# A change to a kernel

A Trainium2 kernel in raw Bass. Each change is traced through the code before it is run; then its result is given, and at the end why.

## The inputs

From the reference program:

~~~python
kernel_name = 'mk_metaformer_d2_conv_nchw128_r2_4f5443'
~~~

The reference program's inputs, by name, type and shape:

~~~text
x: float32 [16, 64, 36, 100]
L0_conv_w_d: float32 [64, 64, 1, 9]
L0_conv_w_u: float32 [64, 64, 1, 9]
L0_conv_w_r: float32 [64, 64, 9, 1]
L0_conv_w_l: float32 [64, 64, 9, 1]
L0_ffn_gate_w: float32 [32, 64]
L0_ffn_gate_b: float32 [32]
L0_ffn_weight1: float32 [32, 65, 256]
L0_ffn_weight2: float32 [32, 257, 64]
L1_conv_w_d: float32 [64, 64, 1, 9]
L1_conv_w_u: float32 [64, 64, 1, 9]
L1_conv_w_r: float32 [64, 64, 9, 1]
L1_conv_w_l: float32 [64, 64, 9, 1]
L1_ffn_W: float32 [64, 64]
L1_ffn_V: float32 [64, 64]
L1_ffn_gamma: float32 [64]
L1_ffn_beta: float32 [64]
~~~

## The kernel

This version passes the check below. Parts that the changes do not touch are left out, as marked.

~~~python
import concourse.bass as bass
from concourse import mybir
from contextlib import ExitStack
B, C, H, W = 16, 64, 36, 100
HB = B // 2
S = H * W
HP, WP = H // 2, W // 2
SLOT = S // 2
HALF = (HB + 1) * SLOT
KT = 9
OFFS = (0, -2, -1, 1, 2)
NO = len(OFFS)
CH_ROWS = 4
CH = CH_ROWS * W
NCH = H // CH_ROWS
RING = 3
E, D1, HID, D2, TOPK = 32, C + 1, 256, 257, 8
NG = 4
TC = 120
NTC = S // TC
SEG = 30
BODY = 4
EPS_C, EPS_T, EPS_BN = 1e-6, 1e-5, 1e-5
GONE = -3e38
def metaformer(nc, x, conv_w, gate_w, gate_b, weight1, weight2, rnn_w, rnn_v, gamma, beta, out, t_dram, x1_dram, x2_dram):
    fp32 = mybir.dt.float32
    ALU = mybir.AluOpType
    ACT = mybir.ActivationFunctionType
    ds = bass.ds
    with ExitStack() as ctx:
        def sb(name, shape):
            return ctx.enter_context(nc.sbuf_tensor(name, shape, fp32))
        def sem(name):
            return ctx.enter_context(nc.semaphore(name))
        img = sb("img", [128, 2 * HALF])
        xl = sb("xl", [128, 2 * S])
        ring = sb("ring", [128, RING * CH])
        sums = sb("sums", [128, RING * CH])
        sq = sb("sq", [128, 2 * CH])
        rstd = sb("rstd", [128, CH])
        pick = sb("pick", [128, 254])
        spread = sb("spread", [128, 5 * 128])
        taps = sb("taps", [128, 4 * NO * 128])
        tt = sums[0:TC, 0:2 * 384]
        pooled = sb("pooled", [D1, B * E])
        ident = sb("ident", [128, 128])
        centre = sb("centre", [128, 128])
        average = sq[:, 0:128]
        gate = sb("gate", [128, 2 * 128])
        gbias = sb("gbias", [128, 1])
        top8 = sb("top8", [128, TOPK])
        stat = sb("stat", [128, 8])
        lhg = sb("lhg", [128, 2 * 128])
        graw = sb("graw", [E, C])
        vt = sb("vt", [65, 64])
        wraw_r = sb("wraw_r", [64, 128])
        wbd = sb("wbd", [128, 128])
        gb = sb("gb", [64, 2])
        bns = sb("bns", [128, NG * 2 * NCH * 6])
        bnm = sb("bnm", [128, 16])
        fold = sb("fold", [128, 128])
        warm = sb("warm", [1, 1])
        eps = sb("eps", [128, 5])
        ones = sb("ones", [1, B])
        PS = [ctx.enter_context(nc.psum_tensor(f"ps{i}", [128, 512], fp32)) for i in range(8)]
        def half(buf, h):
            return buf[h * 64:(h + 1) * 64]
        wraw = xl[:, 0:2 * C * KT]
        wt = xl[0:64, 2 * C * KT:2 * C * KT + 2 * KT * 128].rearrange("p (a k s o) -> p a k s o", a=2, k=KT, s=2)
        hidden = xl[:, S + 1024:S + 2048]
        outt = xl[0:64, S + 2048:S + 2560]
        yb = xl[0:65, 0:BODY * SEG * B].rearrange("p (s b t) -> p s b t", s=BODY, b=B)
        x2b = xl[0:64, 1920:3840].rearrange("p (b t) -> p b t", b=B)
        ob = xl[0:64, 3840:5760].rearrange("p (b t) -> p b t", b=B)
        wsc = [xl[:, 5760 + h * 64:5824 + h * 64] for h in range(2)]
        wrow = xl[0:64, 5888:5952]
        slots = img[:, :].rearrange("p (z b t) -> p z b t", z=2, b=HB + 1)
        lh = slots[:, 0, 1, 0:2 * NG * 128]
        def w1_at(e):
            z, b = [(0, 1), (0, 3), (0, 5), (0, 7), (0, 8)][e // 7]
            return slots[0:D1, z, b, (e % 7) * HID:(e % 7 + 1) * HID]
        def w2_at(c, e):
            return slots[:, 1, 1 + 2 * (2 * c + e // 16), (e % 16) * C:(e % 16 + 1) * C]
        def b2_at(e, n=1):
            if e < 16:
                return slots[0:1, 1, 8, e * C:(e + n) * C]
            return xl[0:1, S + 2560 + (e - 16) * C:S + 2560 + (e - 16 + n) * C]
        setup_dma, consts, gate_t, gate_ready = sem("setup_dma"), sem("consts"), sem("gate_t"), sem("gate_ready")
        centre_ready, pick_ready, spread_ready = sem("centre_ready"), sem("pick_ready"), sem("spread_ready")
        wdma, wtr, wcp, taps_ready = ([sem(f"{n}{l}") for l in range(2)] for n in ("wdma", "wtr", "wcp", "taps_ready"))
        class Norm:
            def __init__(self, n):
# ... lines 93 to 96 left out
                self.centred = sem(f"{n}_centred")
                self.squared = sem(f"{n}_squared")
                self.var = sem(f"{n}_var")
                self.kept = sem(f"{n}_kept")
                self.std = sem(f"{n}_std")
                self.rstd = sem(f"{n}_rstd")
                self.spread = sem(f"{n}_spread")
                self.normed = sem(f"{n}_normed")
                self.mixed = sem(f"{n}_mixed")
                self.taken = sem(f"{n}_taken")
        ln = [Norm(f"ln{i}") for i in range(4)]
        state = [[sem(f"state{l}_{h}") for h in range(2)] for l in range(2)]
        conv = [[sem(f"conv{l}_{h}") for h in range(2)] for l in range(2)]
        relaid = [[sem(f"relaid{l}_{h}") for h in range(2)] for l in range(2)]
        top_max, top_found, exp_done, replaced, inverse, kept_top, prob_ready = (
            sem(n) for n in ("top_max", "top_found", "exp_done", "replaced", "inverse", "kept_top", "prob_ready"))
        prob_saved = sem("prob_saved")
        transposed, pool_mm, pool_read = sem("transposed"), sem("pool_mm"), sem("pool_read")
        tt_ready = [sem(f"tt_ready{j}") for j in range(2)]
        ew_dma, hid_mm, hid_act, eo_mm, outt_ready, lh_zero, lh_tr, lh_ready, lhg_ready = (
            sem(n) for n in ("ew_dma", "hid_mm", "hid_act", "eo_mm", "outt_ready", "lh_zero", "lh_tr", "lh_ready", "lhg_ready"))
        rdma, rnn_t, rnn_w_ready, bn_pe, bn_dve, bn_step, rnn_ready = (
            sem(n) for n in ("rdma", "rnn_t", "rnn_w_ready", "bn_pe", "bn_dve", "bn_step", "rnn_ready"))
        bn_std = sem("bn_std")
        pool_done = sem("pool_done")
# ... lines 122 to 124 left out
        STEPS = [H - 1, H - 2, W - 1, W - 2]
        LINES0 = [1, H, 2 * H - 1, 2 * H + W - 2]
        STEPS0 = [0, H - 1, 2 * H - 3, 2 * H + W - 4]
        LINES = 2 * H + 2 * W - 4
        assert LINES == LINES0[3] + STEPS[3]
        def nat(t):
            v = t if len(t.shape) == 3 else t.rearrange("b c h w -> b c (h w)")
            return v.rearrange("(h b) c t -> h c b t", h=2)
        def nat_all(t):
            return t.rearrange("b c t -> c b t")
        def rows_view(p, h):
            return img[p[0]:p[1], h * HALF:(h + 1) * HALF].rearrange("p (b r j) -> p b r j", r=H, j=WP)
        def cols_view(p, h):
            return img[p[0]:p[1], h * HALF:(h + 1) * HALF].rearrange("p (b r j) -> p b r j", r=W, j=HP)
        LOW, HIGH, ALL = (0, 64), (64, 128), (0, 128)
        SIDE = (LOW, HIGH)
        def shape_of(k):
            rows = k < 2
            view, n, pairs = (rows_view, H, WP) if rows else (cols_view, W, HP)
            if k % 2 == 0:
                return view, int(rows), (lambda s: s), (lambda s: s + 1), pairs
            return view, int(rows), (lambda s: s * -1 + (n - 1)), (lambda s: s * -1 + (n - 2)), pairs
        SRC = [nat(x), nat(x), nat(t_dram), nat(x1_dram)]
        DST = [None, nat(t_dram), nat(x1_dram), nat(x2_dram)]
        EPS = [EPS_C, EPS_T, EPS_C, EPS_T]
        N2 = 2 * NCH
        PER = N2 // RING
        def unit(i, g, v):
            return 2 * g + v if i != 2 else g * -2 + (HB - 1 - v)
        def stat_rows(n):
            return n % 4, 2 * (n // 4)
        def token_pieces(k):
            a, b = k * CH, (k + 1) * CH
            if b <= SLOT:
                return [(0, 0, a, CH)]
            if a >= SLOT:
                return [(0, 1, a - SLOT, CH)]
            return [(0, 0, a, SLOT - a), (SLOT - a, 1, 0, b - SLOT)]
        def slot_tokens(z, b, a, m):
            return slots[:, z, ds(b, 1), a:a + m].rearrange("p b t -> p (b t)")
        def whole(b):
            return slots[:, :, ds(b, 1), :].rearrange("p z b t -> p z (b t)")
        spare = slots[:, :, HB, :]
        def own(eng):
            eng.sem_inc(passed, 1)
        NIT = S // (BODY * SEG)
        HIT = NIT // 2
        block = ctx.enter_context(nc.Block())
        def sp_norm(sp, i, meanwhile=None):
            st = ln[i]
            def turn(g, meanwhile=None):
                units = [sp.snap(unit(i, g, v)) if not isinstance(g, int) else unit(i, g, v) for v in range(2)]
                def chunk(t, n):
                    v, k = n // NCH, n % NCH
                    return t[:, :, ds(units[v], 1), k * CH:(k + 1) * CH].rearrange("h c b t -> h c (b t)")
                def place(buf, n):
                    r = n % RING
                    return buf[:, r * CH:(r + 1) * CH]
# ... lines 183 to 202 left out
            if meanwhile:
                turn(NG - 1, meanwhile)
        def load_w1(sp, part):
            z, b = [(0, 1), (0, 3), (0, 5), (0, 7), (0, 8)][part]
            e0 = 7 * part
            n = min(7, E - e0)
            sp.dma_start(slots[0:D1, z, b, 0:n * HID].rearrange("p (e h) -> p e h", e=n),
                         weight1[e0:e0 + n].rearrange("e d h -> d e h")).then_inc(ew_dma, 16)
        def load_w2(sp, part):
            c, e0 = part // 2, 16 * (part % 2)
            sp.dma_start(slots[:, 1, 1 + 2 * part, 0:16 * C].rearrange("p (e o) -> p e o", e=16),
                         weight2[e0:e0 + 16, c * 128:(c + 1) * 128, :].rearrange("e p o -> p e o")).then_inc(ew_dma, 16)
        def early_weights(sp):
            sp.wait_ge(ln[1].copied, 2 * NG)
            for part in range(1, 4):
                load_w1(sp, part)
                load_w2(sp, part)
            sp.wait_ge(prob_ready, 2 * NG)
            load_w1(sp, 0)
            load_w2(sp, 0)
        def sp_taps(sp, l):
            for q in range(4):
                sp.dma_start(half(wraw, q % 2)[:, (q // 2) * C * KT:(q // 2 + 1) * C * KT],
                             conv_w[4 * l + q].rearrange("o i a b -> o (i a b)")).then_inc(wdma[l], 16)
        @block.sync
        def _(sp):
# ... lines 229 to 237 left out
            sp_norm(sp, 1, meanwhile=lambda: early_weights(sp))
            sp.wait_ge(pool_read, NG)
            sp.wait_ge(prob_saved, NG)
            load_w1(sp, 4)
            for e0 in (0, 16):
# ... lines 243 to 248 left out
            with sp.Fori(0, NIT) as i:
                sp.dma_start(x2b, nat_all(x2_dram)[:, :, ds(i * (BODY * SEG), BODY * SEG)]).then_inc(x2_in, 16)
                sp.wait_ge(added, i * BODY + 2 * BODY)
                sp.dma_start(nat_all(out.rearrange("b c h w -> b c (h w)"))[:, :, ds(i * (BODY * SEG), BODY * SEG)],
# ... lines 253 to 255 left out
        def _(pool):
            done = [0]
            def alone(ins):
                done[0] += 1
                ins.then_inc(pool_done, 1)
                pool.wait_ge(pool_done, done[0])
            for buf, value in ((ident, 0.0), (average, 0.0), (fold, 0.0), (gate, 0.0), (wbd, 0.0), (taps, 0.0), (ones, 1.0),
# ... lines 263 to 291 left out
            pool.wait_ge(lh_ready, 1)
            pool.tensor_copy(lhg[:, :], lh[:, (NG - 1) * 256:NG * 256]).then_inc(lhg_ready, 1)
            with pool.Fori(0, NG - 1) as g:
                pool.wait_ge(ln[2].summed, g * N2 + N2)
                own(pool)
                pool.tensor_copy(lhg[:, :], lh[:, ds(g * -256 + (NG - 2) * 256, 256)]).then_inc(lhg_ready, 1)
        def pe_taps(pe, l):
            pe.wait_ge(wdma[l], 64)
            wk = wraw.rearrange("p (a i k) -> p a k i", a=2, k=KT)
            for a in range(2):
                for k in range(KT):
                    if a == 1 and k % 4 == 0:
                        pe.wait_ge(wcp[l], k // 4 + 1)
                    last = pe.transpose(PS[4 + k // 4][0:64, (k % 4) * 128:(k % 4 + 1) * 128], wk[:, a, k, :], ident[:, :])
                    if k % 4 == 3 or k == KT - 1:
                        last.then_inc(wtr[l], 1)
        def pe_norm(pe, i, before=None, after=None, ending=None):
            st = ln[i]
            source = sums if DST[i] is not None else ring
            with pe.Fori(0, NG) as g:
                for n in range(N2 + 2):
                    if n < N2:
                        r = n % RING
                        if before:
                            for m in ((0, 1) if n == 0 else (n + 1,)):
                                if m < N2:
                                    before(g, m)
                        if i == 0:
                            pe.wait_ge(st.loaded[r], 16 * (g * PER + (n // RING + 1)))
                        else:
                            pe.wait_ge(st.summed, g * N2 + (n + 1))
                        if n >= RING:
                            pe.wait_ge(st.kept, g * N2 + (n - RING + 1))
                        pe.matmul(PS[r][:, 0:CH], centre[:, :], source[:, r * CH:(r + 1) * CH], start=True, stop=True
                                  ).then_inc(st.centred, 1)
                    if n >= 2:
                        m = n - 2
                        q, p = stat_rows(m)
                        c0 = 126 - 32 * q - p
                        pe.wait_ge(st.squared, g * N2 + (m + 1))
                        pe.matmul(PS[3][:, 0:CH], pick[:, c0:c0 + 128], sq[:, (m % 2) * CH:(m % 2 + 1) * CH],
                                  start=(m == 0), stop=(m == N2 - 1)).then_inc(st.var, 1)
                pe.wait_ge(st.rstd, g + 1)
                for n in range(N2 + 2):
                    if n < N2:
                        q, p = stat_rows(n)
                        if n >= RING:
                            pe.wait_ge(st.normed, g * N2 + (n - RING + 1))
                        pe.matmul(PS[n % RING][:, 0:CH], spread[32 * q:32 * q + 32, p * 64:p * 64 + 128],
                                  rstd[32 * q:32 * q + 32, :], start=True, stop=True).then_inc(st.spread, 1)
                    if n >= 2 and after:
                        after(g, n - 2)
                pe.wait_ge(st.normed, g * N2 + N2)
                if ending:
                    ending(g)
                own(pe)
        def pe_sweep(pe, l, k):
            view, s0, src, _, pairs = shape_of(k)
            with pe.Fori(0, STEPS[k]) as s:
                at = pe.snap(src(s))
                for h in range(2):
                    acc = PS[h][:, 0:HB * pairs].rearrange("p (b j) -> p b j", b=HB)
                    v = view(ALL, h)
                    pe.wait_ge(state[l][h], s + LINES0[k])
                    for n, d in enumerate(OFFS):
                        lo, hi = max(0, -d), min(pairs, pairs - d)
                        last = pe.matmul(acc[:, :, lo:hi], taps[:, (k * NO + d + 2) * 128:(k * NO + d + 3) * 128],
                                         v[:, s0:s0 + HB, ds(at, 1), lo + d:hi + d].rearrange("p b r j -> p b (r j)"),
                                         start=(n == 0), stop=(n == NO - 1))
                    last.then_inc(conv[l][h], 1)
        def logits(pe, g, n):
            if n < NCH:
                return
            k = n - NCH
            if k >= 2:
                pe.wait_ge(ln[1].taken, g * NCH + (k - 1))
            pe.wait_ge(ln[1].normed, g * N2 + (n + 1))
            for v in range(2):
                last = pe.matmul(PS[5 + k % 2][:, 0:CH], gate[:, v * 128:(v + 1) * 128],
                                 xl[:, v * S + k * CH:v * S + (k + 1) * CH], start=(v == 0), stop=(v == 1))
            last.then_inc(ln[1].mixed, 1)
        def pooling(pe, g):
            for c in range(NTC + 1):
                if c in (0, NTC // 2):
                    pe.wait_ge(prob_ready, g * 2 + (c // (NTC // 2) + 1))
                    own(pe)
                if c < NTC:
                    bank = PS[5 + c % 2]
                    if c >= 2:
                        pe.wait_ge(tt_ready[c % 2], g * (NTC // 2) + c // 2)
                    pe.transpose(bank[0:TC, 0:128], slots[:, c // (NTC // 2), HB, (c % (NTC // 2)) * TC:(c % (NTC // 2) + 1) * TC], ident[:, :])
                    for v in range(2):
                        last = pe.transpose(bank[0:TC, 128 + v * 128:256 + v * 128],
# ... lines 385 to 395 left out
        def mixture(pe, g, n):
            v, k = n // NCH, n % NCH
            if n == 0:
                pe.wait_ge(lhg_ready, g + 1)
            if n >= 2:
                pe.wait_ge(ln[2].summed, g * N2 + (n - 1))
            for o, z, a, m in token_pieces(k):
                last = pe.matmul(PS[5 + n % 2][:, o:o + m], lhg[:, (1 - v) * 128:(2 - v) * 128],
                                 slot_tokens(z, (HB - 2) - 2 * g, a, m), start=True, stop=True)
            last.then_inc(ln[2].mixed, 1)
        def rnn_input(pe, g, n):
            v, k = n // NCH, n % NCH
            if n >= 2:
                pe.wait_ge(ln[3].taken, g * N2 + (n - 1))
            pe.wait_ge(ln[3].normed, g * N2 + (n + 1))
            for o, z, a, m in token_pieces(k):
                last = pe.matmul(PS[5 + n % 2][:, o:o + m], wbd[:, :], slot_tokens(z, 2 * g + v, a, m), start=True, stop=True)
            last.then_inc(ln[3].mixed, 1)
        def fill_input(pe, bank, h, z, t0, s, c0, w, first):
            acc = PS[bank][0:64, 0:SEG * B].rearrange("p (t b) -> p b t", b=B)
            images = img[:, :].rearrange("p (z n) -> p z n", z=2)[:, ds(z, 1), s * SEG:s * SEG + HB * SLOT]
            tok = images.rearrange("p z (b t) -> p (z b) t", b=HB)[:, :, ds(t0 + c0, w)]
            pe.matmul(acc[:, h * HB:(h + 1) * HB, c0:c0 + w], wsc[h], tok, start=first, stop=True, skip_group_check=True)
        @block.tensor
        def _(pe):
            pe.wait_ge(consts, 1)
            pe.wait_ge(setup_dma, 80)
            pe.transpose(PS[7][0:C, 0:E], graw[:, :], ident[0:E, 0:E]).then_inc(gate_t, 1)
            pe.wait_ge(rdma, 64)
            pe.wait_ge(gate_ready, 1)
            for a in range(2):
                last = pe.transpose(PS[7][0:64, 64 + a * 64:128 + a * 64], wraw_r[:, a * 64:(a + 1) * 64], ident[0:64, 0:64])
            last.then_inc(rnn_t, 1)
            pe_taps(pe, 0)
            pe.wait_ge(wcp[0], 6)
            pe.wait_ge(centre_ready, 1)
            pe.wait_ge(pick_ready, 1)
            pe.wait_ge(spread_ready, 1)
            pe_norm(pe, 0)
            pe.wait_ge(taps_ready[0], 1)
            for k in range(4):
                pe_sweep(pe, 0, k)
            pe.wait_ge(gate_ready, 1)
            pe_norm(pe, 1, after=lambda g, n: logits(pe, g, n), ending=lambda g: pooling(pe, g))
            pe.wait_ge(ew_dma, 16 * 11)
            pv = pooled[:, :].rearrange("p (b e) -> p e b", e=E)
            for e in range(E):
                for c in range(2):
                    last = pe.matmul(PS[e // 16][:, (e % 16) * 32 + c * 16:(e % 16) * 32 + (c + 1) * 16],
                                     w1_at(e)[:, c * 128:(c + 1) * 128], pv[:, e, :], start=True, stop=True)
                if e % 16 == 15:
                    last.then_inc(hid_mm, 1)
            eo = PS[2][0:64, :].rearrange("p (b e) -> p e b", e=E)
            for e in range(E):
                if e % 16 == 0:
                    pe.wait_ge(hid_act, e // 16 + 1)
                for c in range(2):
                    pe.matmul(eo[:, e, :], w2_at(c, e), hidden[:, e * 32 + c * 16:e * 32 + (c + 1) * 16],
                              start=(c == 0), stop=False)
                last = pe.matmul(eo[:, e, :], b2_at(e), ones[:, 0:B], start=False, stop=True)
            last.then_inc(eo_mm, 1)
            pe.wait_ge(outt_ready, 1)
            for g in range(NG):
                last = pe.transpose(PS[3][:, g * 64:(g + 1) * 64], outt[:, g * 128:(g + 1) * 128], ident[0:64, 0:64])
            last.then_inc(lh_tr, 1)
            pe_taps(pe, 1)
            pe.wait_ge(wcp[1], 6)
            pe_norm(pe, 2, before=lambda g, n: mixture(pe, g, n))
            pe.wait_ge(taps_ready[1], 1)
            for k in range(4):
                pe_sweep(pe, 1, k)
            pe.wait_ge(rnn_w_ready, 1)
            pe_norm(pe, 3, after=lambda g, n: rnn_input(pe, g, n))
            pe.wait_ge(bn_dve, 1)
            pe.matmul(PS[7][:, 0:1], fold[:, :], bnm[:, 0:1], start=True, stop=True).then_inc(bn_pe, 1)
            pe.wait_ge(bn_dve, 2)
            pe.matmul(PS[7][:, 2:3], fold[:, :], bnm[:, 3:4], start=True, stop=True).then_inc(bn_pe, 1)
            pe.wait_ge(bn_dve, 3)
            pe.transpose(PS[7][0:64, 64:128], wrow, ident[0:64, 0:64])
            pe.transpose(PS[7][0:1, 128:192], bnm[0:64, 8:9], ident[0:64, 0:64]).then_inc(bn_pe, 1)
            pe.wait_ge(rnn_ready, 1)
            with pe.Fori(0, 2) as z:
                for h in range(2):
                    fill_input(pe, 0, h, z, 0, 0, 0, SEG, h == 0)
                with pe.Fori(0, HIT) as j:
                    t0 = j * (BODY * SEG)
                    for s in range(BODY):
                        for t in range(SEG):
                            n = s * SEG + t
                            if n == 0:
                                pe.wait_ge(step_y, BODY * SEG)
                                pe.sem_clear(step_y)
                            else:
                                pe.wait_ge(step_y, n)
                            if t == 0:
                                pe.sem_inc(seg_done, 1)
                            prev = yb[:, s, :, t - 1] if t else yb[:, (s - 1) % BODY, :, SEG - 1]
                            for c in range(2):
                                last = pe.matmul(PS[s % 2][c * 32:(c + 1) * 32, t * B:(t + 1) * B], vt[:, c * 32:(c + 1) * 32],
                                                 prev, start=False, stop=True, skip_group_check=True)
                            last.then_inc(step_mm, 1)
                            if t < 20:
                                fill_input(pe, (s + 1) % 2, t // 10, z, t0, s + 1, (t % 10) * 3, 3, t == 0)
            pe.wait_ge(step_y, BODY * SEG)
            pe.sem_inc(seg_done, 1)
        def act_relayout(act, l):
            relayout(act, l, 1, lambda o, a: act.activation(o, a, ACT.Copy))
        def relayout(eng, l, h, move):
            eng.wait_ge(state[l][h], LINES0[2] - 1)
            eng.sem_inc(relaid[l][h], 1)
            with eng.Fori(0, HB) as b:
                eng.wait_ge(relaid[l][h], b + 1)
                own(eng)
                for hp in range(2):
                    for wp in range(2):
                        dst = cols_view(SIDE[hp], h)[:, ds(b, 1), wp::2, :].rearrange("p b w j -> p (b w) j")
                        src = rows_view(SIDE[wp], h)[:, ds(b + 1, 1), hp::2, :].rearrange("p b r j -> p j (b r)")
                        last = move(dst, src)
                last.then_inc(relaid[l][h], 1)
            eng.wait_ge(relaid[l][h], HB + 1)
            eng.sem_inc(state[l][h], 1)
        def act_norm(act, i, copy=False, ending=None):
            st = ln[i]
            ahead = copy and not ending
            def natural(g, v, piece):
                h, hp = piece // 2, piece % 2
                dst = half(xl, h)[:, v * S:(v + 1) * S].rearrange("p (r w) -> p r w", w=W)[:, hp::2, :]
                src = cols_view(SIDE[hp], h)[:, ds(unit(i, g, v), 1), :, :].rearrange("p b w j -> p j (b w)")
                ins = act.activation(dst, src, ACT.Copy)
                if piece == 3:
                    ins.then_inc(st.copied, 1)
            def first_pair(g):
                for piece in range(4):
                    natural(g, 0, piece)
            def turn(g, final=False):
                if copy and not ahead:
                    first_pair(g)
                for n in range(N2):
                    act.wait_ge(st.kept, g * N2 + (n + 1))
                    if n >= 2:
                        act.wait_ge(st.var, g * N2 + (n - 1))
                    act.activation(sq[:, (n % 2) * CH:(n % 2 + 1) * CH], xl[:, n * CH:(n + 1) * CH], ACT.Square
                                   ).then_inc(st.squared, 1)
                    if copy and n in (1, 3, 5, 7):
                        natural(g, 1, n // 2)
                act.wait_ge(st.var, g * N2 + N2)
                act.activation(rstd[:, :], PS[3][:, 0:CH], ACT.Sqrt, bias=eps[:, i:i + 1]).then_inc(st.std, 1)
                if ending:
                    ending(g)
                elif copy:
                    if not final:
                        act.wait_ge(st.normed, g * N2 + NCH)
                        own(act)
                        first_pair(g + 1)
                    act.wait_ge(st.normed, g * N2 + N2)
                    own(act)
            if ahead:
                first_pair(0)
                with act.Fori(0, NG - 1) as g:
                    turn(g)
                turn(NG - 1, final=True)
            else:
                with act.Fori(0, NG) as g:
                    turn(g)
        def take_logits(act, g, k):
            act.wait_ge(ln[1].mixed, g * NCH + (k + 1))
            for o, z, a, m in token_pieces(k):
                last = act.activation(spare[:, z, a:a + m], PS[5 + k % 2][:, o:o + m], ACT.Identity, bias=gbias[:, 0:1])
            last.then_inc(ln[1].taken, 1)
        def route(act, g):
            for k in range(NCH):
                take_logits(act, g, k)
            act.activation(warm[:, :], ones[0:1, 0:1], ACT.Exp)
            act.wait_ge(top_found, g + 1)
            own(act)
            act.activation(whole(2 * g), spare, ACT.Exp, bias=stat[:, 0:1], accum_out=stat[:, 1:2]).then_inc(exp_done, 1)
            sums_stored(act, g)
            for c in range(1, NTC, 2):
                take_transposed(act, g, c, lambda o, a: act.activation(o, a, ACT.Copy))
            act.wait_ge(pool_mm, g * NTC + NTC)
            for v in range(2):
                for h in range(2):
                    last = act.activation(pooled[0:C, ds(g * 128 + (2 * v + h) * E, E)],
                                          half(PS[v], h)[:, h * E:(h + 1) * E], ACT.Copy)
            last.then_inc(pool_read, 1)
            act.wait_ge(prob_saved, g + 1)
            own(act)
        def sums_stored(eng, g):
            for r in range(RING):
                eng.wait_ge(ln[1].stored[r], 16 * (g * PER + PER))
            own(eng)
        def take_transposed(eng, g, c, move):
            eng.wait_ge(transposed, g * NTC + (c + 1))
            if c >= 2:
                eng.wait_ge(pool_mm, g * NTC + (c - 1))
            move(tt[:, (c % 2) * 384:(c % 2 + 1) * 384], PS[5 + c % 2][0:TC, 0:384]).then_inc(tt_ready[c % 2], 1)
        @block.scalar
        def _(act):
            act.wait_ge(setup_dma, 80)
            act.wait_ge(consts, 1)
            act_norm(act, 0)
            act_relayout(act, 0)
            for h in range(2):
                act.wait_ge(state[0][h], LINES)
            act_norm(act, 1, copy=True, ending=lambda g: route(act, g))
            for j in range(2):
                act.wait_ge(hid_mm, j + 1)
                act.activation(hidden[:, j * 512:(j + 1) * 512], PS[j][:, :], ACT.Gelu).then_inc(hid_act, 1)
            act_norm(act, 2)
            act_relayout(act, 1)
            for h in range(2):
                act.wait_ge(state[1][h], LINES)
            act_norm(act, 3, copy=True)
            act.wait_ge(bn_pe, 2)
            act.activation(bnm[0:64, 4:5], PS[7][0:64, 2:3], ACT.Sqrt, bias=eps[0:64, 4:5]).then_inc(bn_std, 1)
            act.wait_ge(rnn_ready, 1)
            act.activation(warm[:, :], ones[0:1, 0:1], ACT.Sigmoid)
            with act.Fori(0, NIT) as i:
                for s in range(BODY):
                    act.wait_ge(added, i * BODY + (s + 1))
                    for t in range(SEG):
                        n = s * SEG + t
# ... lines 618 to 621 left out
        def dve_taps(dve, l):
            for a in range(2):
                for j, (k0, k1) in enumerate(((0, 4), (4, 8), (8, 9))):
                    dve.wait_ge(wtr[l], a * 3 + j + 1)
                    dve.tensor_copy(wt[:, a, k0:k1, :, :],
# ... lines 627 to 629 left out
            for q in range(4):
                for ip in range(2):
                    for op in range(2):
# ... lines 633 to 635 left out
                        last = dve.tensor_copy(dst[:, d0 + 2:d1 + 3, op, :], wt[:, q // 2, k0:k0 + 2 * (d1 - d0) + 1:2, q % 2, :])
            last.then_inc(taps_ready[l], 1)
            dve.wait_ge(taps_ready[l], 1)
        def dve_norm(dve, i, later=None, ending=None):
            st = ln[i]
            with dve.Fori(0, NG) as g:
                units = [dve.snap(unit(i, g, v) + 1) for v in range(2)]
                for n in range(N2 + 1):
                    if n < N2 and i > 0:
# ... lines 645 to 652 left out
                        else:
                            dve.wait_ge(st.copied, g * 2 + (v + 1))
                            add = xl[:, v * S + k * CH:v * S + (k + 1) * CH]
                        dve.tensor_tensor(sums[:, r * CH:(r + 1) * CH], add, rc, ALU.add).then_inc(st.summed, 1)
                    if n >= 1:
                        m = n - 1
                        dve.wait_ge(st.centred, g * N2 + (m + 1))
                        dve.tensor_copy(xl[:, m * CH:(m + 1) * CH], PS[m % RING][:, 0:CH]).then_inc(st.kept, 1)
                dve.wait_ge(st.std, g + 1)
                dve.reciprocal(rstd[:, :], rstd[:, :]).then_inc(st.rstd, 1)
                for n in range(N2 + 2):
                    if n < N2:
# ... lines 665 to 675 left out
                        else:
                            for o, z, a, c in token_pieces(k):
                                last = dve.tensor_tensor(slot_tokens(z, 2 * g + v, a, c), xc[:, o:o + c], rs[:, o:o + c], ALU.mult)
                        last.then_inc(st.normed, 1)
                    if n >= 2 and later:
                        later(g, n - 2)
                if ending:
                    ending(g)
        def dve_route(dve, g):
            dve.wait_ge(ln[1].taken, g * NCH + NCH)
            own(dve)
            dve.max(top8[:, :], spare).then_inc(top_max, 1)
            dve.wait_ge(top_max, g + 1)
            dve.tensor_scalar(stat[:, 0:1], top8[:, 0:1], -1.0, None, ALU.mult).then_inc(top_found, 1)
            other = slots[:, :, 1, :]
            dve.match_replace(other, top8[:, :], spare, GONE).then_inc(replaced, 1)
            dve.wait_ge(exp_done, g + 1)
            own(dve)
            dve.reciprocal(stat[:, 2:3], stat[:, 1:2]).then_inc(inverse, 1)
            dve.wait_ge(replaced, g + 1)
            own(dve)
            def keep_top(z):
                dve.scalar_tensor_tensor(out=spare[:, z], in0=other[:, z], scalar=GONE / 2, in1=whole(2 * g)[:, z],
                                         op0=ALU.is_lt, op1=ALU.mult).then_inc(kept_top, 1)
            def scale(z):
                dve.wait_ge(kept_top, g * 2 + (z + 1))
                if z == 0:
                    dve.wait_ge(inverse, g + 1)
                own(dve)
                dve.tensor_scalar(spare[:, z], spare[:, z], stat[:, 2:3], None, ALU.mult).then_inc(prob_ready, 1)
            keep_top(0)
            scale(0)
            sums_stored(dve, g)
            for c in range(0, NTC, 2):
                take_transposed(dve, g, c, lambda o, a: dve.tensor_copy(o, a))
                if c == 0:
                    keep_top(1)
                if c == 2:
                    scale(1)
        def dve_sweep(dve, l, k):
            view, s0, _, target, pairs = shape_of(k)
            with dve.Fori(0, STEPS[k]) as s:
                at = dve.snap(target(s))
                for h in range(2):
                    acc = PS[h][:, 0:HB * pairs].rearrange("p (b j) -> p b j", b=HB)
                    line = view(ALL, h)[:, s0:s0 + HB, ds(at, 1), :].rearrange("p b r j -> p b (r j)")
                    dve.wait_ge(conv[l][h], s + (STEPS0[k] + 1))
                    dve.scalar_tensor_tensor(out=line, in0=acc, scalar=0.0, in1=line, op0=ALU.max, op1=ALU.add
                                             ).then_inc(state[l][h], 1)
        def dve_layer(dve, l):
            dve.wait_ge(ln[2 * l].normed, NG * N2)
            for h in range(2):
                dve.sem_inc(state[l][h], 1)
            dve_sweep(dve, l, 0)
            dve_sweep(dve, l, 1)
            relayout(dve, l, 0, lambda o, a: dve.tensor_copy(o, a))
            dve_sweep(dve, l, 2)
            dve_sweep(dve, l, 3)
        def bn_take(dve, g, n):
            dve.wait_ge(ln[3].mixed, g * N2 + (n + 1))
            dve.bn_stats(bns[:, ds(g * (N2 * 6) + n * 6, 6)], PS[5 + n % 2][:, 0:CH]).then_inc(ln[3].taken, 1)
        @block.vector
        def _(dve):
            dve.wait_ge(consts, 1)
            dve.tensor_tensor(centre[:, :], ident[:, :], average[:, :], ALU.subtract).then_inc(centre_ready, 1)
            dve.wait_ge(gate_t, 1)
            for v in range(2):
                for h in range(2):
                    c0 = v * 128 + v * 64 + h * E
# ... lines 745 to 757 left out
            dve.wait_ge(lh_tr, 1)
            for g in range(NG):
                for v in range(2):
                    for h in range(2):
# ... lines 762 to 767 left out
            dve_norm(dve, 3, later=lambda g, n: bn_take(dve, g, n))
            def link(ins, n):
                ins.then_inc(bn_step, 1)
                dve.wait_ge(bn_step, n)
            dve.wait_ge(ln[3].taken, NG * N2)
            dve.bn_aggr(bnm[:, 0:2], bns[:, :]).then_inc(bn_dve, 1)
            dve.wait_ge(bn_pe, 1)
            link(dve.tensor_tensor(bnm[:, 2:3], bnm[:, 0:1], PS[7][:, 0:1], ALU.subtract), 1)
            dve.scalar_tensor_tensor(out=bnm[:, 3:4], in0=bnm[:, 2:3], scalar=bnm[:, 2:3], in1=bnm[:, 1:2],
                                     op0=ALU.mult, op1=ALU.add).then_inc(bn_dve, 1)
            dve.wait_ge(bn_std, 1)
            link(dve.reciprocal(bnm[0:64, 5:6], bnm[0:64, 4:5]), 2)
# ... lines 780 to 793 left out
            with dve.Fori(0, NIT) as i:
                dve.wait_ge(x2_in, i * 16 + 16)
                dve.wait_ge(out_st, i * 16 + 16)
                for s in range(BODY):
                    dve.wait_ge(seg_done, i * BODY + (s + 2))
                    dve.tensor_tensor(ob[:, :, s * SEG:(s + 1) * SEG], x2b[:, :, s * SEG:(s + 1) * SEG], yb[0:64, s, :, :],
                                      ALU.add).then_inc(added, 1)
_INS = ['x', 'L0_conv_w_d', 'L0_conv_w_u', 'L0_conv_w_r', 'L0_conv_w_l', 'L0_ffn_gate_w', 'L0_ffn_gate_b', 'L0_ffn_weight1',
        'L0_ffn_weight2', 'L1_conv_w_d', 'L1_conv_w_u', 'L1_conv_w_r', 'L1_conv_w_l', 'L1_ffn_W', 'L1_ffn_V', 'L1_ffn_gamma',
        'L1_ffn_beta']
_OUTS = [((B, C, H, W), 'float32')]
def kernel(**inputs):
# ... lines 806 to 811 left out
    for name in _INS:
        v = _np.ascontiguousarray(inputs[name])
        arrays[f"in_{name}_dram"] = v
        a[name] = nc.dram_tensor(f"in_{name}_dram", v.shape, _mybir.dt.from_np(v.dtype), kind="ExternalInput").ap()
    outs = [nc.dram_tensor(f"out_{i}_dram", shape, _mybir.dt.from_np(_np.dtype(dtype)), kind="ExternalOutput").ap()
            for i, (shape, dtype) in enumerate(_OUTS)]
    scratch = [nc.dram_tensor(f"{n}_dram", (B, C, S), _mybir.dt.float32, kind="Internal").ap() for n in ("t", "x1", "x2")]
# ... lines 819 to 824 left out
~~~

## The check

Each version is built for the chip and then run in the instruction-level simulator with its race detector on. The run must end, and the outputs must be finite and agree with the reference within bounds. A version can fail by a data race, a semaphore race, a deadlock, NaN or inf, wrong values, a read of memory that it has not written, or a refusal by the build. The simulator fills memory that was never written with NaN and refuses most reads of bytes that still belong to an earlier tile.

## Change 1, to the kernel above

~~~diff
--- before.py
+++ after.py
@@ -18,6 +18,9 @@
 NG = 4
 TC = 120
 NTC = S // TC
+EDGE = 2
+SPLIT_TAPS = 2 * 4 * NO * 128
+SPLIT_LINES = 4 * HB * (WP + HP + 4 * EDGE)
 SEG = 30
 BODY = 4
 EPS_C, EPS_T, EPS_BN = 1e-6, 1e-5, 1e-5
@@ -33,10 +36,12 @@
         def sem(name):
             return ctx.enter_context(nc.semaphore(name))
         img = sb("img", [128, 2 * HALF])
+        with nc.sbuf_tensor("split", [128, SPLIT_TAPS + SPLIT_LINES], mybir.dt.float32r) as split:
+            pass
         xl = sb("xl", [128, 2 * S])
+        sq = sb("sq", [128, 2 * CH])
         ring = sb("ring", [128, RING * CH])
         sums = sb("sums", [128, RING * CH])
-        sq = sb("sq", [128, 2 * CH])
         rstd = sb("rstd", [128, CH])
         pick = sb("pick", [128, 254])
         spread = sb("spread", [128, 5 * 128])
@@ -74,6 +79,11 @@
         ob = xl[0:64, 3840:5760].rearrange("p (b t) -> p b t", b=B)
         wsc = [xl[:, 5760 + h * 64:5824 + h * 64] for h in range(2)]
         wrow = xl[0:64, 5888:5952]
+        taps_part = [split[:, p * 4 * NO * 128:(p + 1) * 4 * NO * 128] for p in range(2)]
+        def split_line(rows, h, part):
+            n = HB * ((WP if rows else HP) + 2 * EDGE)
+            a = SPLIT_TAPS + (0 if rows else 4 * HB * (WP + 2 * EDGE)) + (2 * h + part) * n
+            return split[:, a:a + n].rearrange("p (b j) -> p b j", b=HB)
         slots = img[:, :].rearrange("p (z b t) -> p z b t", z=2, b=HB + 1)
         lh = slots[:, 0, 1, 0:2 * NG * 128]
         def w1_at(e):
@@ -106,6 +116,9 @@
                 self.taken = sem(f"{n}_taken")
         ln = [Norm(f"ln{i}") for i in range(4)]
         state = [[sem(f"state{l}_{h}") for h in range(2)] for l in range(2)]
+        hi = [[sem(f"hi{l}_{h}") for h in range(2)] for l in range(2)]
+        lo = [[sem(f"lo{l}_{h}") for h in range(2)] for l in range(2)]
+        edges, taps_hi, taps_lo = ([sem(f"{n}{l}") for l in range(2)] for n in ("edges", "taps_hi", "taps_lo"))
         conv = [[sem(f"conv{l}_{h}") for h in range(2)] for l in range(2)]
         relaid = [[sem(f"relaid{l}_{h}") for h in range(2)] for l in range(2)]
         top_max, top_found, exp_done, replaced, inverse, kept_top, prob_ready = (
@@ -144,6 +157,13 @@
             if k % 2 == 0:
                 return view, int(rows), (lambda s: s), (lambda s: s + 1), pairs
             return view, int(rows), (lambda s: s * -1 + (n - 1)), (lambda s: s * -1 + (n - 2)), pairs
+        def each_step(eng, k, step):
+            n, first = STEPS[k], sum(STEPS[:k])
+            with eng.Fori(0, n // 2) as j:
+                for u in range(2):
+                    step(j * 2 + u, [PS[2 * ((first + u) % 2) + h] for h in range(2)])
+            if n % 2:
+                step(n - 1, [PS[2 * (first % 2) + h] for h in range(2)])
         SRC = [nat(x), nat(x), nat(t_dram), nat(x1_dram)]
         DST = [None, nat(t_dram), nat(x1_dram), nat(x2_dram)]
         EPS = [EPS_C, EPS_T, EPS_C, EPS_T]
@@ -346,19 +366,24 @@
                     ending(g)
                 own(pe)
         def pe_sweep(pe, l, k):
-            view, s0, src, _, pairs = shape_of(k)
-            with pe.Fori(0, STEPS[k]) as s:
-                at = pe.snap(src(s))
+            rows, pairs = k < 2, shape_of(k)[4]
+            def step(s, banks):
                 for h in range(2):
-                    acc = PS[h][:, 0:HB * pairs].rearrange("p (b j) -> p b j", b=HB)
-                    v = view(ALL, h)
-                    pe.wait_ge(state[l][h], s + LINES0[k])
-                    for n, d in enumerate(OFFS):
-                        lo, hi = max(0, -d), min(pairs, pairs - d)
-                        last = pe.matmul(acc[:, :, lo:hi], taps[:, (k * NO + d + 2) * 128:(k * NO + d + 3) * 128],
-                                         v[:, s0:s0 + HB, ds(at, 1), lo + d:hi + d].rearrange("p b r j -> p b (r j)"),
-                                         start=(n == 0), stop=(n == NO - 1))
-                    last.then_inc(conv[l][h], 1)
+                    acc = banks[h][:, 0:HB * pairs].rearrange("p (b j) -> p b j", b=HB)
+                    def products(tap_part, line_part):
+                        for d in OFFS:
+                            t0 = (k * NO + d + 2) * 128
+                            ins = pe.matmul(acc, taps_part[tap_part][:, t0:t0 + 128],
+                                            split_line(rows, h, line_part)[:, :, d + EDGE:d + EDGE + pairs],
+                                            start=(tap_part == line_part == 0 and d == OFFS[0]),
+                                            stop=(line_part == 1 and d == OFFS[-1]))
+                        return ins
+                    pe.wait_ge(hi[l][h], s + LINES0[k])
+                    products(0, 0)
+                    products(1, 0)
+                    pe.wait_ge(lo[l][h], s + LINES0[k])
+                    products(0, 1).then_inc(conv[l][h], 1)
+            each_step(pe, k, step)
         def logits(pe, g, n):
             if n < NCH:
                 return
@@ -432,7 +457,7 @@
             pe.wait_ge(pick_ready, 1)
             pe.wait_ge(spread_ready, 1)
             pe_norm(pe, 0)
-            pe.wait_ge(taps_ready[0], 1)
+            pe.wait_ge(taps_lo[0], 1)
             for k in range(4):
                 pe_sweep(pe, 0, k)
             pe.wait_ge(gate_ready, 1)
@@ -461,7 +486,7 @@
             pe_taps(pe, 1)
             pe.wait_ge(wcp[1], 6)
             pe_norm(pe, 2, before=lambda g, n: mixture(pe, g, n))
-            pe.wait_ge(taps_ready[1], 1)
+            pe.wait_ge(taps_lo[1], 1)
             for k in range(4):
                 pe_sweep(pe, 1, k)
             pe.wait_ge(rnn_w_ready, 1)
@@ -498,10 +523,15 @@
                                 fill_input(pe, (s + 1) % 2, t // 10, z, t0, s + 1, (t % 10) * 3, 3, t == 0)
             pe.wait_ge(step_y, BODY * SEG)
             pe.sem_inc(seg_done, 1)
+        def split_taps(act, l):
+            act.wait_ge(taps_ready[l], 1)
+            act.wait_ge(ln[2 * l].normed, NG * N2)
+            act.activation(taps_part[0], taps[:, :], ACT.Copy).then_inc(taps_hi[l], 1)
         def act_relayout(act, l):
             relayout(act, l, 1, lambda o, a: act.activation(o, a, ACT.Copy))
         def relayout(eng, l, h, move):
             eng.wait_ge(state[l][h], LINES0[2] - 1)
+            eng.wait_ge(lo[l][h], LINES0[2] - 1)
             eng.sem_inc(relaid[l][h], 1)
             with eng.Fori(0, HB) as b:
                 eng.wait_ge(relaid[l][h], b + 1)
@@ -594,6 +624,7 @@
             act.wait_ge(setup_dma, 80)
             act.wait_ge(consts, 1)
             act_norm(act, 0)
+            split_taps(act, 0)
             act_relayout(act, 0)
             for h in range(2):
                 act.wait_ge(state[0][h], LINES)
@@ -602,6 +633,7 @@
                 act.wait_ge(hid_mm, j + 1)
                 act.activation(hidden[:, j * 512:(j + 1) * 512], PS[j][:, :], ACT.Gelu).then_inc(hid_act, 1)
             act_norm(act, 2)
+            split_taps(act, 1)
             act_relayout(act, 1)
             for h in range(2):
                 act.wait_ge(state[1][h], LINES)
@@ -712,23 +744,53 @@
                     keep_top(1)
                 if c == 2:
                     scale(1)
+        def split_first(dve, l, k, h):
+            view, s0, _, _, pairs = shape_of(k)
+            line = view(ALL, h)[:, s0:s0 + HB, 0, :]
+            parts = [split_line(k < 2, h, part)[:, :, EDGE:EDGE + pairs] for part in range(2)]
+            dve.wait_ge(state[l][h], LINES0[k])
+            dve.tensor_copy(parts[0], line).then_inc(hi[l][h], 1)
+            dve.wait_ge(hi[l][h], LINES0[k])
+            dve.tensor_tensor(parts[1], line, parts[0], ALU.subtract).then_inc(lo[l][h], 1)
         def dve_sweep(dve, l, k):
             view, s0, _, target, pairs = shape_of(k)
-            with dve.Fori(0, STEPS[k]) as s:
-                at = dve.snap(target(s))
+            def step(s, banks):
+                at = target(s) if isinstance(s, int) else dve.snap(target(s))
                 for h in range(2):
-                    acc = PS[h][:, 0:HB * pairs].rearrange("p (b j) -> p b j", b=HB)
+                    acc = banks[h][:, 0:HB * pairs].rearrange("p (b j) -> p b j", b=HB)
                     line = view(ALL, h)[:, s0:s0 + HB, ds(at, 1), :].rearrange("p b r j -> p b (r j)")
+                    parts = [split_line(k < 2, h, part)[:, :, EDGE:EDGE + pairs] for part in range(2)]
                     dve.wait_ge(conv[l][h], s + (STEPS0[k] + 1))
+                    own(dve)
+                    dve.scalar_tensor_tensor(out=parts[0], in0=acc, scalar=0.0, in1=line, op0=ALU.max, op1=ALU.add
+                                             ).then_inc(hi[l][h], 1)
                     dve.scalar_tensor_tensor(out=line, in0=acc, scalar=0.0, in1=line, op0=ALU.max, op1=ALU.add
                                              ).then_inc(state[l][h], 1)
+                    dve.wait_ge(hi[l][h], s + (LINES0[k] + 1))
+                    dve.wait_ge(state[l][h], s + (LINES0[k] + 1))
+                    own(dve)
+                    dve.tensor_tensor(parts[1], line, parts[0], ALU.subtract).then_inc(lo[l][h], 1)
+            each_step(dve, k, step)
         def dve_layer(dve, l):
             dve.wait_ge(ln[2 * l].normed, NG * N2)
             for h in range(2):
                 dve.sem_inc(state[l][h], 1)
+            for rows in (True, False):
+                for h in range(2):
+                    for part in range(2):
+                        for at in (0, (WP if rows else HP) + EDGE):
+                            last = dve.tensor_copy(split_line(rows, h, part)[:, :, at:at + EDGE],
+                                                   pick[:, 0:HB * EDGE].rearrange("p (b j) -> p b j", b=HB))
+            last.then_inc(edges[l], 1)
+            for h in range(2):
+                split_first(dve, l, 0, h)
+            dve.wait_ge(taps_hi[l], 1)
+            dve.tensor_tensor(taps_part[1], taps[:, :], taps_part[0], ALU.subtract).then_inc(taps_lo[l], 1)
             dve_sweep(dve, l, 0)
             dve_sweep(dve, l, 1)
             relayout(dve, l, 0, lambda o, a: dve.tensor_copy(o, a))
+            for h in range(2):
+                split_first(dve, l, 2, h)
             dve_sweep(dve, l, 2)
             dve_sweep(dve, l, 3)
         def bn_take(dve, g, n):
~~~

### Trace

1. The hunks in order.
- Constants: `EDGE`, `SPLIT_TAPS` = 2·4·5·128 = 5120, `SPLIT_LINES` = 4·8·(50+18+8) = 2432.
- Allocation: `split`, float32r, 7552 words, is opened and closed just before `xl`; `sq` moves directly behind `xl`.
- Views: `taps_part`, `split_line`.
- Semaphores: `hi`, `lo`, `edges`, `taps_hi`, `taps_lo`.
- `each_step`: two steps per trip over PS[0..3].
- `pe_sweep`: 15 float32r products per half in place of 5.
- PE waits `taps_lo` instead of `taps_ready`.
- ACT: `split_taps` is added, and `relayout` also waits on `lo`.
- DVE: `split_first`, the two-part step, edge fills and the `taps_lo` subtraction.

2. Where does `split` lie? Its block closes before `xl` opens, so the space is handed back and `xl` takes the same base. `xl` is 7200 words and `sq` is 800, so 8000 in all. The 7552 words of `split` end at `sq` word 352, and neither `ring` nor `sums` is touched. No lasting space is added. The aliasing must therefore be ordered by semaphores.

3. Line offsets. Row lines have n = 8·54 = 432, so they occupy 5120..6848. Column lines have n = 8·22 = 176: h0 hi 6848..7024, h0 lo 7024..7200, h1 hi 7200..7376, h1 lo 7376..7552. The last two lie in `sq`. Everything stays inside the tensor.

4. Can the first writes to `split` meet old users of `xl` or `sq`? ACT has `act.wait_ge(ln[2 * l].normed, NG * N2)` and DVE has the same wait at the head of `dve_layer`. The last `normed` follows every read of `xl`. PE's `var` reads of `sq` precede `std`, then `rstd`, then `normed`. `average` in `sq` is consumed by `centre` at setup, before norm 0. `taps_ready` covers the `wt` reads. Closed for both layers as far as the printed lines go; some SP and Pool lines are left out.

5. Can the next norm overwrite `split` too early? ACT passes `state >= LINES` while the last `lo` subtraction may still run. `first_pair` writes xl[0:3600], which holds only taps. The last matmuls on them finished before `conv`, which gated `state`. The outstanding subtraction writes only 7024..7200 or 7376..7552. ACT writes the upper half of `xl`, and `sq`, only after a `kept`. That increment comes from a later DVE instruction, and the Trainium skill's PSUM page calls the VectorE queue strict FIFO. The norm's `kept` copies also wait on PE's `centred`, which waits on DVE's `summed`, issued after the subtraction. The overlap closes.

6. Counts on `hi`, per half. `split_first` gives 1 and PE step 0 waits 1. Sweep 0 step s raises it to s+2, and DVE waits s + 1 + 1. After 35 steps it is 36 = LINES0[1]; after 34 more, 70. The second `split_first` gives 71 = LINES0[2]; after 99, 170 = LINES0[3]; after 98, 268 = LINES. `lo` runs alike, so the new relayout wait of 70 is met. `state` gets its 71st from the relayout, and `split_first(…, 2, h)` waits for exactly that.

7. Which line do the parts hold at a turn? Sweep 0 ends with target 35, and sweep 1 begins with source n−1 = 35, so the parts are right. Sweep 2 ends on target 99 and sweep 3 starts at source 99. Sweep 2 starts on column 0, which `split_first` reads after the relayout.

8. Banks. The `first` values are 0, 35, 69, 168. Sweep 0's last step 34 uses set 0, and sweep 1's first uses 35 % 2 = 1. Sweep 1's last, 68, uses set 0; sweep 2 begins at 69 with set 1, its tail at 167 uses 69 % 2 = 1, and sweep 3 begins with set 0. The alternation is unbroken.

9. PSUM conflict? PE step s may start on `hi` while DVE's second read of step s−1's bank goes on. That bank is in the other set. PE returns to it at step s+1, after `hi` of step s, which DVE issued behind `dve.wait_ge(state[l][h], s + (LINES0[k] + 1))` of the earlier step. No collision. At norm entry `pe_norm` 1 waits `summed`, and norm 0 ended with all of `normed`.

10. Reuse of the line parts. DVE overwrites `parts[0]` only after `conv`, carried by the last of the 15 matmuls. The skill's TensorE page says matmuls complete in program order, so `parts[1]` is free as well. The subtraction waits on both `hi` and `state`, closing the same-engine read-after-write on `line` and `parts[0]`. The two scalar_tensor_tensor reads use the old `line`; the first does not write it.

11. Relayout overwrites image bytes that a pending subtraction may be reading. `eng.wait_ge(lo[l][h], LINES0[2] - 1)` closes this for ACT on half 1 and DVE on half 0.

12. Are the edges written and zero? Each line gets columns 0..1 and pairs+2..pairs+3. Offset −2 starts at column 0, and offset 2 ends at pairs+4. The source is `pick[:, 0:16]`. PE's windows start at c0 = 126 − 32q − p, minimum 22, so these columns were never read before. PE's selection implies that nonzero entries lie near 126. The fill of `pick` is in left-out lines, so whether it covers all columns cannot be confirmed. `edges` has no waiter, but PE's `taps_lo` wait follows later DVE work on the same FIFO. DVE's order after Pool's fill comes through `pick_ready`, PE and the norm.

13. Taps. ACT rounds all 2560 words into part 0, and DVE waits `taps_hi`, then subtracts. PE's `taps_lo` wait covers both. Layer 1's rewrite of `taps` follows those reads. Could this block? ACT finishes norm 0 or 2 before `split_taps`; the DVE norm needs nothing from it. No cycle is found.

14. Values. The product start is only the first of 15, `tap_part == line_part == 0` with offset 0, and every matmul writes the whole 8·pairs output (400 or 144 columns, inside one bank). The kept terms are hi·hi, lo·hi and hi·lo; lo·lo is dropped, a tiny term. ReLU and add are unchanged.

15. Operands. Both matmul operands are float32r views, and all their bytes are written through float32r views by DVE or ACT: `tensor_copy`, `tensor_tensor`, `scalar_tensor_tensor`, `activation`. Each scalar_tensor_tensor has one PSUM input. Line widths 50 and 18 are even. For odd starts, d + EDGE = 1 or 3, the Trainium skill states element alignment only, which 4 bytes meet. Two-input SBUF operations start at partition 0 in both. `lo` and `hi` as locals are gone from `pe_sweep`, so the closures see the semaphores.

16. Weighing. No race, count error or wrong term was found. The riskiest new access is the last `lo` subtraction into bytes of `xl` and `sq` after `state` has released ACT; it is closed by `act.wait_ge(st.kept, …)` and by `first_pair` touching only xl[0:3600]. Left open are the unseen fill of `pick` and the builder's treatment of a view whose allocation has closed. A pass is forecast.

Verdict before the run: it passes the check (chance of passing: 77 in 100).

### Result

The version passed the check.

## Why change 1 passed

A near version failed with a data race:

~~~text
RaceCondition: Single-core race (core 0)
WRITE(img) without proper synchronization with prior op READ(img) which is DVE instruction #829, but this WRITE is only synchronized with DVE instructions through #828.
Prior Instruction I-6239 : DVE TensorTensor out=[dt.float32r@split_set+6418:[[7552, 128], [54, 8], [1, 50]]] in=[dt.float32@img_set:R[DVE_tmp_6233][[32400, 128], [1800, 8], [1, 50]], dt.float32r@split_set+5986:[[7552, 128], [54, 8], [1, 50]]] op=AluOpType.subtract  update:S[lo0_1]++1
[cut]
~~~

From that version to this one:

~~~diff
--- before.py
+++ after.py
@@ -532,4 +532,5 @@
         def relayout(eng, l, h, move):
             eng.wait_ge(state[l][h], LINES0[2] - 1)
+            eng.wait_ge(lo[l][h], LINES0[2] - 1)
             eng.sem_inc(relaid[l][h], 1)
             with eng.Fori(0, HB) as b:
~~~

The easiest place to break is the end of sweep 1. There the last `dve.tensor_tensor(parts[1], line, parts[0], ALU.subtract)` for half 1 still reads a row of `img`, while `act_relayout` on another engine is about to rewrite that half through `cols_view`. `state[l][h]` is raised by the instruction before the subtraction, so reaching `LINES0[2] - 1` = 70 says only that the line was written. The added `eng.wait_ge(lo[l][h], LINES0[2] - 1)` waits for the read too: one `split_first`, 35 steps and 34 steps give 70.

The near version lacks only that wait. Its message names a DVE subtraction with `update:S[lo0_1]++1` as the unordered reader of `img`. Its operands fit layer 0, half 1: 5120 + 3·432 + 2 = 6418 and 5120 + 2·432 + 2 = 5986. The write was synchronized only through #828, likely the `scalar_tensor_tensor` that raises `state`. The writer is cut off, likely ACT's relayout copy. The rule, from the message and the code: a semaphore raised by one DVE instruction does not cover a read by the next.

On a chip. No chip run of this version is shown, and a pass in the simulator leaves that open.

The trace in hindsight. The forecast was right. Step 11 decided it, with the `lo` total of 70 from step 6. Step 12 has one false number: "minimum 22". With `N2` = 18, the largest shift is at n = 15 (q = 3, p = 6), so c0 is at least 24; columns 0 to 15 are still outside every window. That step also rested on the left-out fill of `pick`. The pass settles, for the simulator only, that the edges hold usable values and that the builder accepts `split` after its block has closed. Step 4 leaned in part on left-out lines as well.

To carry over. When a change adds a later read of a buffer after the instruction that raises the existing semaphore, check every cross-engine overwriter that waits on that semaphore: unless another of its waits already covers the new read, as the wait on `kept` does in step 5, it must also wait for the new read, and the count must be recomputed at that point.
